# A change to a kernel

A Trainium2 kernel in Tile for eight cores. Each change is traced through the code before it is run; then its result is given, and at the end why.

## The inputs

From the reference program:

~~~python
kernel_name = 'mk_sandwich_d1_jaxref_r8_1efdc5'
~~~

The reference program's inputs, by name, type and shape, before any split over the cores:

~~~text
L0_attn_in_sequence_bwc: bfloat16 [2, 2048, 128]
L0_attn_projection_1nck: bfloat16 [1, 16, 128, 8]
L0_attn_halves: bfloat16 [16, 28]
L0_attn_diagonals_nk: bfloat16 [16, 8]
L0_attn_mixer_w: bfloat16 [128, 128]
L0_attn_mixer_b: bfloat16 [128]
L0_ffn_gate_w: bfloat16 [8, 128]
L0_ffn_beta: bfloat16 [8]
L0_ffn_gate_proj_w: bfloat16 [8, 128, 256]
L0_ffn_up_proj_w: bfloat16 [8, 128, 256]
L0_ffn_down_proj_w: bfloat16 [8, 256, 128]
L0_ffn_shared_gate_w: bfloat16 [1, 128, 256]
L0_ffn_shared_up_w: bfloat16 [1, 128, 256]
L0_ffn_shared_down_w: bfloat16 [1, 256, 128]
~~~

## The kernel

This version passes the check below.

~~~python
from contextlib import ExitStack
import ml_dtypes
import numpy as np
import concourse.bass as bass
from concourse import mybir
from concourse.libnrt import PhysicalAddress, get_dma_mask_from_physical
from concourse.replica_groups import logical_to_physical_core_id
A = mybir.AluOpType
F = mybir.ActivationFunctionType
X = mybir.AxisListType.X
bf = mybir.dt.bfloat16
f32 = mybir.dt.float32
E = mybir.EngineType
EPS = 1e-5
LAG = 16
KSEL = 2
CHUNKS = ((0,), (1,), (2,), (3,))
NC = len(CHUNKS)
TIE = 1e-6
def input_shard_spec():
    return {"L0_attn_in_sequence_bwc": ("core_a", ("core_b", "hbm"), None)}
def _consts():
    mask = np.kron(np.eye(16), np.ones((8, 8))).astype(np.float32)
    sym = np.zeros((8, 8, 36), np.float32)
    iu, ju = np.triu_indices(8, 1)
    for n, (i, j) in enumerate(zip(iu, ju)):
        sym[i, j, n] = 1
        sym[j, i, n] = 1
    for d in range(8):
        sym[d, d, 28 + d] = 1
    sym = np.tile(sym.reshape(8, 288), (16, 1))
    tie = np.tile(-TIE / 2 * np.arange(8, dtype=np.float32), (128, 1))
    s3 = np.zeros((128, 2), np.float32)
    s3[:, 1] = 1
    s3[1] = (1, -1)
    return np.concatenate([mask, sym, tie, s3], 1).astype(ml_dtypes.bfloat16)
def kernel(tc, ins, outs):
    nc = tc.nc
    x = ins["L0_attn_in_sequence_bwc"]
    out = outs[0]
    c1_d = nc.inline_tensor(_consts(), name="c1")
    V, S, P, T = nc.vector, nc.scalar, nc.gpsimd, nc.tensor
    mm = T.matmul
    with ExitStack() as es:
        sb = es.enter_context(tc.sbuf_pool(name="sb", bufs=1))
        wk = es.enter_context(tc.sbuf_pool(name="wk", bufs=2))
        fw = {
            n: es.enter_context(tc.sbuf_pool(name="f" + n, bufs=b)) for n, b in (("sg", 19), ("hh", 7), ("xet", 8))
        }
        psg = es.enter_context(tc.psum_pool(name="psg", bufs=2))
        psu = es.enter_context(tc.psum_pool(name="psu", bufs=2))
        psm = es.enter_context(tc.psum_pool(name="psm", bufs=2))
        psa = es.enter_context(tc.psum_pool(name="psa", bufs=1))
        es.enter_context(tc.manual_schedule(engines={E.PE, E.DVE, E.Activation, E.SP, E.Pool}))
        def pst(tag, shape, dt=f32):
            pool = {"pg": psg, "pu": psu, "pm": psm, "aa": psa, "ab": psa}[tag]
            return pool.tile(shape, dt, name=tag)
        def sbt(shape, dt, name):
            return sb.tile(shape, dt, name=name)
        def bc(ap, n):
            return ap.rearrange("p (t o) -> p t o", o=1).to_broadcast([128, ap.shape[1], n])
        xs = sbt([128, 4, 128], bf, "xs")
        nc.sync.dma_start(out=xs[:, 0:2], in_=x[0, 0:256].rearrange("(p t) c -> p t c", t=2))
        q = sbt([128, 16, 8], bf, "q")
        nc.sync.dma_start(out=q[:], in_=ins["L0_attn_projection_1nck"][0].rearrange("n c k -> c n k"))
        for i in range(2):
            nc.sync.dma_start(
                out=xs[64 * i : 64 * i + 64, 2:4],
                in_=x[0, 256:512].rearrange("(j a i) c -> i a j c", j=2, i=2)[i],
            )
        c1t = sbt([128, 426], bf, "c1t")
        nc.sync.dma_start(out=c1t[:], in_=c1_d[:, :])
        msk, sym, tie, s3 = c1t[:, 0:128], c1t[:, 128:416], c1t[:, 416:424], c1t[0:3, 424:426]
        hd = sbt([128, 36], bf, "hd")
        hv = ins["L0_attn_halves"][:, :].rearrange("n (o i) -> n o i", o=1).to_broadcast([16, 8, 28])
        dv = ins["L0_attn_diagonals_nk"][:, :].rearrange("n (o i) -> n o i", o=1).to_broadcast([16, 8, 8])
        nc.sync.dma_start(out=hd[:, 0:28], in_=hv)
        nc.sync.dma_start(out=hd[:, 28:36], in_=dv)
        gwt = sbt([128, 8], bf, "gwt")
        nc.sync.dma_start(out=gwt[:], in_=ins["L0_ffn_gate_w"][:, :].rearrange("e c -> c e"))
        wm = sbt([128, 128], bf, "wm")
        nc.sync.dma_start(out=wm[:], in_=ins["L0_attn_mixer_w"][:, :])
        bcol = sbt([128, 1], bf, "bcol")
        nc.sync.dma_start(out=bcol[:], in_=ins["L0_attn_mixer_b"][:].rearrange("(c o) -> c o", o=1))
        betat = sbt([128, 8], bf, "betat")
        nc.sync.dma_start(out=betat[:], in_=ins["L0_ffn_beta"][:].partition_broadcast(128))
        wg = sbt([128, 9, 256], bf, "wg")
        wu = sbt([128, 9, 256], bf, "wu")
        wd = sbt([128, 9, 2, 128], bf, "wd")
        nc.sync.dma_start(out=wg[:, 8], in_=ins["L0_ffn_shared_gate_w"][0])
        nc.sync.dma_start(out=wu[:, 8], in_=ins["L0_ffn_shared_up_w"][0])
        nc.sync.dma_start(out=wd[:, 8], in_=ins["L0_ffn_shared_down_w"][0].rearrange("(p j) h -> p j h", j=2))
        def load_experts(w, name, h):
            e = slice(h * 4, h * 4 + 4)
            pat = "e (p j) h -> p e j h" if w is wd else "e h m -> h e m"
            kw = {"j": 2} if w is wd else {}
            return nc.sync.dma_start(out=w[:, e], in_=ins[f"L0_ffn_{name}_proj_w"][e].rearrange(pat, **kw))
        warm = sbt([128, 128], bf, "warm")
        V.memset(warm[:], 0.5)
        idf = sbt([128, 128], f32, "idf")
        V.memset(idf[:], 0.0)
        P.affine_select(
            out=idf[:], in_=idf[:], compare_op=A.not_equal, fill=1.0, base=0,
            pattern=[[-1, 128]], channel_multiplier=1,
        )
        dum = sbt([128, 2], f32, "dum")
        V.memset(dum[:], 1.0)
        epst = sbt([128, 1], f32, "epst")
        V.memset(epst[:], EPS)
        nhalf = sbt([128, 4], f32, "nhalf")
        V.memset(nhalf[:], -0.5)
        S.activation(dum[:, 0:1], dum[:, 1:2], F.Sqrt)
        pid = nc.vector.partition_id()
        base = (pid // 4) * 4
        idt = sbt([128, 128], bf, "idt")
        V.tensor_copy(idt[:], idf[:])
        idb = idt[:]
        jg = sbt([128, 144], bf, "jg")
        V.tensor_scalar(jg[:, 0:128], idf[:], -1.0 / 128, None, A.add)
        jc = jg[:, 0:128]
        def keep_warm(tile, n):
            for _ in range(n):
                mm(tile, warm[:], warm[:], start=True, stop=True)
        dt0 = pst("ab", [128, 128])
        keep_warm(dt0[:], 18)
        cw = sbt([128, 4, 128], bf, "cw")
        P.memset(cw[:], 0.0)
        sall = sbt([128, 8, 8], f32, "sall")
        och = [sbt([128, len(ts), 128], bf, f"och{c}") for c, ts in enumerate(CHUNKS)]
        every = [sbt([(128, 64, 64)[i], 8, 2, 128], bf, f"ev{i}") for i in range(3)]
        cc = es.enter_context(
            tc.collective(
                replica_groups=[list(range(8))], shared_outs=[sall[:]] + [ev[:] for ev in every], sems=1 + NC
            )
        )
        xt = sbt([128, 4, 128], bf, "xt")
        st = sbt([128, 4, 6], f32, "st")
        mv = sbt([128, 4, 2], f32, "mv")
        for h in range(2):
            px = pst("pm", [128, 2, 128], bf)
            for i in range(2):
                T.transpose(px[:, i], xs[:, 2 * h + i], idb)
            if h == 0:
                S.copy(xt[:, 0:2], px[:])
                keep_warm(dt0[:], 5)
                qf = q[:].rearrange("c n k -> c (n k)")
                pq = pst("pu", [128, 128])
                mm(pq[:], jc, qf, start=True, stop=True)
                qhl = sbt([128, 2, 128], bf, "qhl")
                S.copy(qhl[:, 0], pq[:])
                pqt = pst("pu", [128, 128])
                mm(pqt[:], qf, jc, start=True, stop=True)
        S.copy(xt[:, 2:4], px[:])
        m1, v1 = mv[:, :, 0], mv[:, :, 1]
        v1e = sbt([128, 4], f32, "v1e")
        rr1 = sbt([128, 4], f32, "rr1")
        for h in range(2):
            ts = slice(2 * h, 2 * h + 2)
            V.bn_stats(st[:, 2 * h], xs[:, 2 * h])
            if h:
                V.tensor_tensor(qhl[:, 1], pq[:], qhl[:, 0], A.subtract)
            V.bn_stats(st[:, 2 * h + 1], xs[:, 2 * h + 1])
            for t in (2 * h, 2 * h + 1):
                V.bn_aggr(mv[:, t], st[:, t])
            V.tensor_scalar(v1e[:, ts], v1[:, ts], EPS, None, A.add)
            V.reciprocal(rr1[:, ts], v1e[:, ts])
        r1 = sbt([128, 4], f32, "r1")
        sd1 = sbt([128, 4], f32, "sd1")
        for ts in (slice(0, 2), slice(2, 4)):
            S.activation(r1[:, ts], rr1[:, ts], F.Sqrt)
        mp = sbt([128, 8, 36], bf, "mp")
        P.tensor_tensor(
            mp[:],
            sym.rearrange("p (j i) -> p j i", j=8),
            hd[:].rearrange("p (o i) -> p o i", o=1).to_broadcast([128, 8, 36]),
            A.mult,
        )
        pz = [pst("pg", [128, 2, 128]), pst("pg", [128, 1, 128]), pst("aa", [128, 1, 128])]
        zs = sbt([128, 4, 128], bf, "zs")
        for p, ts in zip((pz[:1], pz[1:]), ((0, 1), (2, 3))):
            for k in range(2):
                for t in ts:
                    mm(
                        p[(t - ts[0]) % len(p)][:, t if t < 2 else 0], xt[:, t], qhl[:, k],
                        start=(k == 0 and t != 1), stop=(k == 1 and t != 0),
                    )
        V.tensor_tensor(zs[:, 0:2], pz[0][:], bc(r1[:, 0:2], 128), A.mult)
        S.activation(zs[:, 2], pz[1][:, 0], F.Copy, scale=r1[:, 2:3])
        V.tensor_scalar(zs[:, 3], pz[2][:, 0], r1[:, 3:4], None, A.mult)
        S.activation(sd1[:], v1e[:], F.Sqrt)
        qct = sbt([128, 128], f32, "qct")
        S.copy(qct[:], pqt[:])
        sd3 = sbt([128, 4, 3], bf, "sd3")
        P.tensor_copy(sd3[:, :, 0], sd1[:])
        P.tensor_copy(sd3[:, :, 1], sd3[:, :, 0])
        P.tensor_tensor(sd3[:, :, 2], sd1[:], sd3[:, :, 0], A.subtract)
        keep_warm(dt0[:], 6)
        pt = pst("pm", [128, 128])
        for t in range(4):
            mm(pt[:], zs[:, t], zs[:, t], start=(t == 0), stop=(t == 3))
        keep_warm(dt0[:], 8)
        m8 = sbt([128, 8], f32, "m8")
        V.tensor_reduce(m8[:], mp[:], X, A.add)
        tm = sbt([128, 128], f32, "tm")
        V.tensor_tensor(tm[:], pt[:], msk, A.mult)
        sc = sbt([128, 8], f32, "sc")
        V.tensor_reduce(sc[:], tm[:].rearrange("p (n l) -> p l n", n=16), X, A.add)
        mbd = sbt([128, 16, 8], f32, "mbd")
        P.tensor_tensor(
            mbd[:],
            msk.rearrange("p (n l) -> p n l", n=16),
            m8[:].rearrange("p (o l) -> p o l", o=1).to_broadcast([128, 16, 8]),
            A.mult,
        )
        inc = cc.remote_dma_broadcast_einops(
            sall[:], sc[:], remote_sem=cc.sems[0], repeat="R p f -> S p R f"
        )
        cc.wait_inc(cc.sems[0], inc, acquire=[sall[:]])
        pgc = pst("pu", [128, 8])
        mm(pgc[:], jc, gwt[:], start=True, stop=True)
        S.activation(jg[:, 128:136], pgc[:], F.Copy, scale=0.5)
        V.scalar_tensor_tensor(jg[:, 136:144], pgc[:], 0.5, jg[:, 128:136], A.mult, A.subtract)
        psd = pst("aa", [3, 4, 128], bf)
        for t in range(4):
            T.transpose(psd[:, t], sd3[:, t], idb)
        sdt = sbt([3, 4, 128], bf, "sdt")
        S.copy(sdt[:], psd[:])
        e1 = sbt([128, 4], f32, "e1")
        P.tensor_scalar(e1[:], v1e[:], EPS, None, A.mult)
        bt = sbt([128, 8], f32, "bt")
        V.scalar_tensor_tensor(bt[:], betat[:], 0.5, tie, A.mult, A.add)
        pqm = pst("pu", [128, 128])
        mm(pqm[:], mbd[:].rearrange("p n l -> p (n l)"), qct[:], start=True, stop=True)
        keep_warm(dt0[:], 5)
        qmt = sbt([128, 128], f32, "qmt")
        S.copy(qmt[:], pqm[:])
        pw = pst("pu", [128, 136])
        mm(pw[:], wm[:], jg[:, 0:136], start=True, stop=False)
        mm(pw[:, 128:136], wm[:], jg[:, 136:144], start=False, stop=True)
        wma = sbt([128, 136], f32, "wma")
        S.copy(wma[:], pw[:])
        pb = pst("pu", [3, 136])
        s3f = sbt([3, 2], f32, "s3f")
        P.tensor_copy(s3f[:], s3)
        bh = sbt([3, 136], bf, "bh")
        b3c = bcol[:].to_broadcast([128, 3])
        mm(pb[:], b3c, jg[:, 0:136], start=True, stop=False)
        mm(pb[:, 128:136], b3c, jg[:, 136:144], start=False, stop=True)
        keep_warm(dt0[:], 3)
        S.copy(bh[:], pb[:])
        ssum = sbt([128, 8], f32, "ssum")
        ssum_i = V.tensor_reduce(ssum[:], sall[:, bass.ds(base, 4), :].rearrange("p r l -> p l r"), X, A.add)
        for h in range(2):
            for w, name in ((wg, "gate"), (wu, "up"), (wd, "down")):
                tc.add_manual_dep(
                    load_experts(w, name, h).ins,
                    ssum_i.ins.name,
                    mybir.DependencyInfo(mybir.DependencyClass.Sync, mybir.DependencyReason.DATA),
                    reason="exchange first",
                )
        sbd = sbt([128, 16, 8], f32, "sbd")
        V.tensor_tensor(
            sbd[:],
            msk.rearrange("p (n l) -> p n l", n=16),
            ssum[:].rearrange("p (o l) -> p o l", o=1).to_broadcast([128, 16, 8]),
            A.mult,
        )
        bs = sbt([3, 136], f32, "bs")
        V.tensor_scalar(bs[:], bh[:], s3f[:, 1:2], None, A.mult)
        b3 = sbt([3, 136], bf, "b3")
        V.scalar_tensor_tensor(b3[:], pb[:], s3f[:, 0:1], bs[:], A.mult, A.add)
        pv = pst("pm", [128, 136])
        mm(pv[:], sbd[:].rearrange("p n l -> p (n l)"), wma[:], start=True, stop=True)
        vv = sbt([128, 136], f32, "vv")
        S.copy(vv[:], pv[:])
        keep_warm(dt0[:], 6)
        pw2 = pst("pm", [128, 136])
        mm(pw2[:], qmt[:], vv[:], start=True, stop=True)
        pu_ = [pst(t, [128, 128]) for t in ("pg", "pu", "aa", "ab")]
        for t in range(4):
            mm(pu_[t][:], sdt[:, t], b3[:, 0:128], start=True, stop=False)
        dt2 = pst("pg", [128, 128])
        keep_warm(dt2[:], 3)
        w2 = sbt([128, 2, 136], bf, "w2")
        S.copy(w2[:, 0], pw2[:])
        V.tensor_tensor(w2[:, 1], pw2[:], w2[:, 0], A.subtract)
        pug = pst("pm", [128, 4, 8])
        for k in range(2):
            for t in range(4):
                mm(pu_[t][:], xt[:, t], w2[:, k, 0:128], start=False, stop=(k == 1))
        for t in range(4):
            for k in range(2):
                mm(pug[:, t], xt[:, t], w2[:, k, 128:136], start=(t == 0 and k == 0), stop=False)
        for t in range(4):
            mm(pug[:, t], sdt[:, t], b3[:, 128:136], start=False, stop=(t == 3))
        pxg = pst("pm", [128, 4, 8])
        for t in range(4):
            for k in range(2):
                mm(
                    pxg[:, t], xt[:, t], jg[:, 128 + 8 * k : 136 + 8 * k],
                    start=(t == 0 and k == 0), stop=(t == 3 and k == 1),
                )
        keep_warm(dt2[:], 20)
        ss = sbt([128, 4], f32, "ss")
        c2 = sbt([128, 4], f32, "c2")
        def square(t):
            ja = wk.tile([128, 128], f32, name="ja")
            S.activation(ja[:], pu_[t][:], F.Square, scale=128**-0.5, accum_out=ss[:, t : t + 1])
        def cov(t):
            jb = wk.tile([128, 128], f32, name="jb")
            V.scalar_tensor_tensor(
                jb[:], pu_[t][:], 1.0 / 64, xs[:, t], A.mult, A.mult, accum_out=c2[:, t : t + 1]
            )
        t4 = {n: sbt([128, 4], f32, n) for n in ("a4", "ra", "g1", "g2", "p4", "v3", "rv", "r2", "r3")}
        a4, ra, g1, g2, p4, v3, rv, r2, r3 = (t4[n] for n in ("a4", "ra", "g1", "g2", "p4", "v3", "rv", "r2", "r3"))
        xg, lg, lh, lr, lb, mx, sel, th = (
            sbt([128, 4, 8], f32, n) for n in ("xg", "lg", "lh", "lr", "lb", "mx", "sel", "th")
        )
        y1 = sbt([128, 4, 128], f32, "y1")
        x2 = sbt([128, 4, 128], bf, "x2")
        h, B = slice(0, 1), slice(1, 4)
        def make_y1(t):
            V.scalar_tensor_tensor(y1[:, t], pu_[t][:], r2[:, t : t + 1], xs[:, t], A.mult, A.add)
        def make_x2(eng, t):
            eng.tensor_scalar(x2[:, t], y1[:, t], m1[:, t : t + 1], r3[:, t : t + 1], A.subtract, A.mult)
        xb = [None] * NC
        def make_xt(c):
            pxt = pst("pg" if c == 0 else "pm", [128, 128], bf)
            T.transpose(pxt[:], x2[:, c], idb)
            if c == 0:
                keep_warm(dt2[:], 6)
            return pxt
        def make_xb(c, pxt=None):
            pxt = pxt or make_xt(c)
            xb[c] = sbt([128, 1, 128], bf, f"xb{c}")
            (V.tensor_copy if c < 1 else S.copy)(xb[c][:, 0], pxt[:])
        square(0)
        cov(2)
        V.tensor_tensor(a4[:, h], ss[:, h], e1[:, h], A.add)
        cov(3)
        V.reciprocal(ra[:, h], a4[:, h])
        square(1)
        square(2)
        S.activation(r2[:, h], ra[:, h], F.Sqrt)
        square(3)
        S.copy(xg[:], pxg[:])
        cov(0)
        V.scalar_tensor_tensor(g2[:, h], ss[:, h], ra[:, h], v1e[:, h], A.mult, A.add)
        cov(1)
        V.scalar_tensor_tensor(v3[:, h], c2[:, h], r2[:, h], g2[:, h], A.mult, A.add)
        V.tensor_tensor(a4[:, B], ss[:, B], e1[:, B], A.add)
        V.reciprocal(rv[:, h], v3[:, h])
        S.activation(r3[:, h], rv[:, h], F.Sqrt)
        V.reciprocal(ra[:, B], a4[:, B])
        S.activation(r2[:, B], ra[:, B], F.Sqrt)
        S.activation(dum[:, 0:1], dum[:, 1:2], F.Silu)
        P.tensor_tensor(g1[:, B], ss[:, B], ra[:, B], A.mult)
        P.tensor_tensor(g2[:, B], g1[:, B], v1e[:, B], A.add)
        make_y1(0)
        V.scalar_tensor_tensor(lg[:, 0], pug[:, 0], r2[:, h], xg[:, 0], A.mult, A.add)
        make_x2(V, 0)
        S.activation(th[:, 0], lg[:, 0], F.Tanh, scale=r3[:, h])
        V.tensor_tensor(p4[:, B], c2[:, B], r2[:, B], A.mult)
        V.scalar_tensor_tensor(lb[:, 0], lg[:, 0], r3[:, h], bt[:], A.mult, A.add)
        V.tensor_tensor(v3[:, B], p4[:, B], g2[:, B], A.add)
        for ts in (slice(1, 2), slice(2, 4)):
            P.tensor_tensor(r3[:, ts], v3[:, ts], nhalf[:, ts], A.pow)
        make_xb(0)
        V.max(mx[:, 0], lb[:, 0])
        V.tensor_tensor(lh[:, B], pug[:, B], bc(r2[:, B], 8), A.mult)
        V.tensor_scalar(sel[:, 0], lb[:, 0], mx[:, 0, 1:2], None, A.is_ge)
        make_y1(1)
        P.tensor_tensor(lg[:, B], lh[:, B], xg[:, B], A.add)
        P.tensor_tensor(lr[:, B], lg[:, B], bc(r3[:, B], 8), A.mult)
        P.tensor_tensor(
            lb[:, B], lr[:, B], bt[:].rearrange("p (o e) -> p o e", o=1).to_broadcast([128, 3, 8]), A.add
        )
        split = (((8,), (0, 1), (2, 3), (4, 5), (6, 7)), ((8, 0), (1, 2), (3, 4), (5, 6), (7,)))
        steps = [(c, es_) for c in range(NC) for es_ in split[c // 2]]
        steps[4], steps[5] = steps[5], steps[4]
        NS = len(steps)
        first = {c: min(n for n in range(NS) if steps[n][0] == c) for c in range(NC)}
        last = {c: max(n for n in range(NS) if steps[n][0] == c) for c in range(NC)}
        sgs, pus, xes, hhs = {}, {}, {}, {}
        acc = [None] * NC
        ct = sbt([128, 4, 128], bf, "ct")
        cbc = sbt([128, 8, 4, 128], bf, "cbc")
        def new(n, tile):
            c, es_ = steps[n]
            w = len(es_) * 2 * len(CHUNKS[c]) * 128
            return tile[:, 0:w].rearrange("p (k j t q) -> p k j t q", k=len(es_), j=2, t=len(CHUNKS[c]))
        def project(n, tag, w, rhs):
            pt_ = new(n, pst(tag, [128, 512]))
            for k, e in enumerate(steps[n][1]):
                for j in range(2):
                    mm(pt_[:, k, j], w[:, e, j::2], rhs[k], start=True, stop=True)
            return pt_
        def gate(n):
            c, es_ = steps[n]
            pg = project(n, "pg", wg, [xb[c][:]] * len(es_))
            sgs[n] = new(n, fw["sg"].tile([128, 512], bf, name="sg"))
            S.activation(sgs[n], pg, F.Silu)
        def up(n):
            pus[n] = project(n, "pm" if n > 8 and n % 3 == 0 else "pu", wu, xes[n])
        def hidden(n):
            hhs[n] = new(n, fw["hh"].tile([128, 512], bf, name="hh"))
            us = pus[n]
            if n == NS - 2:
                us = new(n, fw["hh"].tile([128, 512], bf, name="hh"))
                S.copy(us, pus[n])
                S.activation(dum[:, 0:1], dum[:, 1:2], F.Sqrt)
            V.tensor_tensor(hhs[n], sgs[n], us, A.mult)
        def by_pe(n):
            return 0 < n <= KSEL
        def scaled(n):
            c, es_ = steps[n]
            t0, nt = CHUNKS[c][0], len(CHUNKS[c])
            xes[n] = [xb[c][:]] * len(es_)
            routed = [e for e in es_ if e != 8]
            if not routed:
                return
            e0, ne = routed[0], len(routed)
            xet = fw["xet"].tile([128, ne, nt, 128], bf, name="xet")
            xin = xb[c][:].rearrange("p (o t) q -> p o t q", o=1).to_broadcast([128, ne, nt, 128])
            if by_pe(n) or n in (3, 5, 6, 7, 8):
                ps = pst("ab" if n == 2 else "pm", [128, ne, nt, 128])
                for k, e in enumerate(routed):
                    mm(
                        ps[:, k], idt[:, e : e + 1].to_broadcast([128, 128]), ct[:, t0 : t0 + nt],
                        start=True, stop=True,
                    )
            if by_pe(n):
                V.tensor_tensor(xet[:], ps[:], xin, A.mult)
            else:
                if n in (3, 5, 6, 7, 8):
                    S.copy(cbc[:, e0 : e0 + ne, t0 : t0 + nt], ps[:])
                P.tensor_tensor(xet[:], xin, cbc[:, e0 : e0 + ne, t0 : t0 + nt], A.mult)
            for k, e in enumerate(es_):
                if e != 8:
                    xes[n][k] = xet[:, e - e0]
        def spread(e, ts):
            nc.sync.dma_start(
                out=cbc[:, e, ts],
                in_=ct[e : e + 1, ts].rearrange("o (z t) q -> o z t q", z=1).to_broadcast(
                    [1, 128, ts.stop - ts.start, 128]
                ),
            )
        def down(n):
            c, es_ = steps[n]
            if n == first[c]:
                acc[c] = pst(("aa", "ab")[c % 2], [128, len(CHUNKS[c]), 128])
            for i in range(len(CHUNKS[c])):
                for k, e in enumerate(es_):
                    for j in range(2):
                        mm(
                            acc[c][:, i],
                            hhs[n][:, k, j, i],
                            wd[:, e, j],
                            start=(n == first[c] and i == 0 and k == 0 and j == 0),
                            stop=(n == last[c] and i == len(CHUNKS[c]) - 1 and k == len(es_) - 1 and j == 1),
                        )
        s4 = sbt([128, 4, 6], f32, "s4")
        v4 = sbt([128, 4, 2], f32, "v4")
        fc = sbt([128, 4, 128], f32, "fc")
        r4 = sbt([128, 4], f32, "r4")
        mr = sbt([128, 4], f32, "mr")
        ve = sbt([128, 4], f32, "ve")
        def norm(c, part):
            t = CHUNKS[c][0]
            col = slice(t, t + 1)
            if part == 0:
                V.bn_stats(s4[:, t], acc[c][:, 0])
            elif part == 1:
                V.bn_aggr(v4[:, t], s4[:, t])
            elif part == 2:
                V.tensor_scalar(ve[:, col], v4[:, t, 1:2], EPS, None, A.add)
            elif part == 3:
                P.tensor_tensor(r4[:, col], ve[:, col], nhalf[:, 0:1], A.pow)
            elif part == 4:
                S.activation(fc[:, t], acc[c][:, 0], F.Copy, scale=r4[:, col])
                S.activation(mr[:, col], v4[:, t, 0:1], F.Copy, scale=r4[:, col])
            elif c < 2:
                V.scalar_tensor_tensor(och[c][:, 0], fc[:, t], mr[:, col], y1[:, t], A.subtract, A.add)
            else:
                P.tensor_tensor(och[c][:, 0], fc[:, t], y1[:, t], A.add)
        out8 = out[:, :, :].rearrange("b (r n) h -> (b r) n h", r=4)
        def store(c):
            if c == 1:
                o = out8[:, 0:256].rearrange("r (p t) h -> p r t h", t=2)
            else:
                o = out8[:, 128 * c : 128 * c + 128].rearrange("r (a i) h -> a r i h", i=2)
            nc.sync.dma_start(out=o, in_=every[c - 1][:])
        def send(*cs):
            for arm in tc.SwitchCoreId([E.Pool, E.SP], n=128):
                r = arm.logical % 8
                phys = [
                    logical_to_physical_core_id(arm.logical - r + k, arm.node_id_4, trn_type="TRN2") for k in range(8)
                ]
                masks = [get_dma_mask_from_physical(p, phys[0]) for p in phys]
                home = PhysicalAddress.from_phys(phys[0], node_id=arm.node_id_4)
                total = sum(bin(m).count("1") for m in masks)
                for c in cs:
                    if c < 2:
                        pairs = [(every[0][:, r, c], och[c][:, 0])]
                    else:
                        pairs = [(every[c - 1][:, r, i], och[c][64 * i : 64 * i + 64, 0]) for i in range(2)]
                    for dst, src in pairs:
                        cc.remote_dma(
                            dst, src, remote_sem=cc.sems[1 + c],
                            pid=home.pnc, routing_id=home.rid, dma_engine_mask=masks[r],
                        )
                for c in cs:
                    if r == 0 and c > 0:
                        if c == 1:
                            cc.wait_inc(cc.sems[1], total, acquire=[every[0][:, :, 0]])
                        cc.wait_inc(
                            cc.sems[1 + c], total * (1 if c == 1 else 2),
                            acquire=[every[0][:, :, 1] if c == 1 else every[c - 1][:]],
                        )
                        store(c)
        def lead(n):
            return 5 if n < 6 else 4 if n < 10 else 3
        def downs(n):
            return range(n - 1, n) if 2 <= n < LAG else () if n == LAG else range(n - 2, n - 1) if n > LAG else ()
        def advance(n, xets):
            for k in range(xets + 1, min(n + 4 + (n >= last[1] + 2), NS - 1) + 1 if n >= 2 else 0):
                scaled(k)
                xets = k
            return xets
        scaled(0)
        gate(0)
        up(0)
        gate(1)
        V.scalar_tensor_tensor(cw[:, 0, 0:8], th[:, 0], 1.0, sel[:, 0], A.add, A.mult)
        make_x2(V, 1)
        pc = pst("pm", [128, 1, 128], bf)
        T.transpose(pc[:, 0], cw[:, 0], idb)
        V.tensor_scalar(ct[:, 0], pc[:, 0], 0.5, None, A.mult)
        make_y1(2)
        make_y1(3)
        gate(2)
        pxt = make_xt(1)
        make_xb(1, pxt)
        scaled(1)
        gate(3)
        for t in range(1, 4):
            V.max(mx[:, t], lb[:, t])
        hidden(0)
        V.tensor_tensor(sel[:, B], lb[:, B], mx[:, B, 1:2].to_broadcast([128, 3, 8]), A.is_ge)
        scaled(2)
        up(1)
        S.activation(th[:, B], lr[:, B], F.Tanh)
        V.scalar_tensor_tensor(cw[:, B, 0:8], th[:, B], 1.0, sel[:, B], A.add, A.mult)
        scaled(3)
        scaled(4)
        gate(4)
        scaled(5)
        gate(5)
        up(2)
        hidden(1)
        pc = pst("pm", [128, 3, 128], bf)
        for t in range(3):
            T.transpose(pc[:, t], cw[:, t + 1], idb)
        V.tensor_scalar(ct[:, B], pc[:], 0.5, None, A.mult)
        down(0)
        make_x2(P, 2)
        hidden(2)
        for e, t in ((6, 1), (7, 1), (0, 2), (1, 2), (2, 2), (3, 2), (4, 2), (5, 2)):
            spread(e, slice(t, 4))
        gates, xets = 5, 5
        for n in range(NS):
            if n == 9:
                make_xb(3)
            if n == 4:
                make_x2(P, 3)
            if n == last[0] + 3:
                norm(0, 2)
            if n > 4:
                xets = advance(n, xets)
            for c in range(3):
                if n == last[c] + 2:
                    norm(c, 0)
            if 2 <= n < NS - 1:
                up(n + 1)
                hidden(n + 1)
            if n <= 4:
                xets = advance(n, xets)
            if n == 4:
                make_xb(2)
            if n == last[0] + 2:
                norm(0, 1)
            if n == last[1] + 2:
                norm(1, 1)
                norm(1, 2)
                norm(1, 3)
            if n == last[1] + 4:
                norm(0, 5)
            if n == last[1] + 5:
                norm(1, 5)
                send(0, 1)
            if n == last[2] + 2:
                norm(2, 1)
                P.tensor_scalar(ve[:, 2:3], v4[:, 2, 1:2], EPS, None, A.add)
                norm(2, 3)
            if n == last[2] + 4:
                V.tensor_scalar(fc[:, 2], acc[2][:, 0], v4[:, 2, 0:1], r4[:, 2:3], A.subtract, A.mult)
                norm(2, 5)
            for k in downs(n):
                down(k)
            while gates < min(n + lead(n), NS - 1):
                gates += 1
                gate(gates)
            if n == last[0] + 3:
                norm(0, 3)
                norm(0, 4)
            if n == last[1] + 3:
                norm(1, 4)
        down(NS - 2)
        down(NS - 1)
        c = NC - 1
        norm(c, 0)
        norm(c, 1)
        S.activation(r4[:, 3:4], v4[:, 3, 1:2], F.Sqrt, bias=epst[:])
        V.tensor_scalar(fc[:, 3], acc[c][:, 0], v4[:, 3, 0:1], None, A.subtract)
        V.reciprocal(r4[:, 3:4], r4[:, 3:4])
        V.scalar_tensor_tensor(och[c][:, 0], fc[:, 3], r4[:, 3:4], y1[:, 3], A.mult, A.add)
        send(2, 3)
~~~

## The check

Each version is built for the chip and then run in the instruction-level simulator with its race detector on. The run must end, and the outputs must be finite and agree with the reference within bounds. A version can fail by a data race, a semaphore race, a deadlock, NaN or inf, wrong values, a read of memory that it has not written, or a refusal by the build. The simulator fills memory that was never written with NaN and refuses most reads of bytes that still belong to an earlier tile. Tile gives a tile its slot at its first write; tiles of one tag take their slots in the order in which the code first writes them, while other ready work may be reordered; a deadlock over slots is found when the kernel is built. The race detector takes semaphore waits and drains, with what follows from them, as order. Queue order serves between TensorE's matmuls and transposes, except in the row-tile case below; on another engine it does not order a compute instruction's write after an earlier compute instruction's read, whatever the distance. It also counts as data races, when nothing orders them, two engines on one PSUM bank and 32-partition quadrant, reads included; two matmuls from different row tiles of one tiling mode into one bank and quadrant; and two Pool instructions in which different Q7 cores both read or both write the same 16 partitions, the cores being counted from each operand's start partition. A wait on an engine's compute instruction covers its earlier compute instructions. Most reads of SBUF or PSUM bytes last written under another tensor's name are refused, padding included.

## Change 1, to the kernel above

~~~diff
--- before.py
+++ after.py
@@ -61,10 +61,10 @@
             return ap.rearrange("p (t o) -> p t o", o=1).to_broadcast([128, ap.shape[1], n])
         xs = sbt([128, 4, 128], bf, "xs")
         nc.sync.dma_start(out=xs[:, 0:2], in_=x[0, 0:256].rearrange("(p t) c -> p t c", t=2))
-        q = sbt([128, 16, 8], bf, "q")
-        nc.sync.dma_start(out=q[:], in_=ins["L0_attn_projection_1nck"][0].rearrange("n c k -> c n k"))
+        qn = sbt([16, 128, 8], bf, "qn")
+        nc.scalar.dma_start(out=qn[:], in_=ins["L0_attn_projection_1nck"][0])
         for i in range(2):
-            nc.sync.dma_start(
+            (nc.sync, nc.scalar)[i].dma_start(
                 out=xs[64 * i : 64 * i + 64, 2:4],
                 in_=x[0, 256:512].rearrange("(j a i) c -> i a j c", j=2, i=2)[i],
             )
@@ -136,21 +136,26 @@
         xt = sbt([128, 4, 128], bf, "xt")
         st = sbt([128, 4, 6], f32, "st")
         mv = sbt([128, 4, 2], f32, "mv")
-        for h in range(2):
-            px = pst("pm", [128, 2, 128], bf)
-            for i in range(2):
-                T.transpose(px[:, i], xs[:, 2 * h + i], idb)
-            if h == 0:
-                S.copy(xt[:, 0:2], px[:])
-                keep_warm(dt0[:], 5)
-                qf = q[:].rearrange("c n k -> c (n k)")
-                pq = pst("pu", [128, 128])
-                mm(pq[:], jc, qf, start=True, stop=True)
-                qhl = sbt([128, 2, 128], bf, "qhl")
-                S.copy(qhl[:, 0], pq[:])
-                pqt = pst("pu", [128, 128])
-                mm(pqt[:], qf, jc, start=True, stop=True)
+        q = sbt([128, 16, 8], bf, "q")
+        px = pst("pm", [128, 2, 128], bf)
+        for i in range(2):
+            T.transpose(px[:, i], xs[:, i], idb)
+        S.copy(xt[:, 0:2], px[:])
+        pqn = pst("pu", [128, 8, 16], bf)
+        for k in range(8):
+            T.transpose(pqn[:, k], qn[:, :, k], idt[0:16, 0:16])
+        px = pst("pm", [128, 2, 128], bf)
+        for i in range(2):
+            T.transpose(px[:, i], xs[:, 2 + i], idb)
+        keep_warm(dt0[:], 2)
+        qf = q[:].rearrange("c n k -> c (n k)")
+        pq = pst("pu", [128, 128])
+        mm(pq[:], jc, qf, start=True, stop=True)
+        qhl = sbt([128, 2, 128], bf, "qhl")
+        pqt = pst("pu", [128, 128])
+        mm(pqt[:], qf, jc, start=True, stop=True)
         S.copy(xt[:, 2:4], px[:])
+        S.copy(qhl[:, 0], pq[:])
         m1, v1 = mv[:, :, 0], mv[:, :, 1]
         v1e = sbt([128, 4], f32, "v1e")
         rr1 = sbt([128, 4], f32, "rr1")
@@ -160,6 +165,8 @@
             if h:
                 V.tensor_tensor(qhl[:, 1], pq[:], qhl[:, 0], A.subtract)
             V.bn_stats(st[:, 2 * h + 1], xs[:, 2 * h + 1])
+            if not h:
+                V.tensor_copy(q[:], pqn[:].rearrange("c k n -> c n k"))
             for t in (2 * h, 2 * h + 1):
                 V.bn_aggr(mv[:, t], st[:, t])
             V.tensor_scalar(v1e[:, ts], v1[:, ts], EPS, None, A.add)
~~~

### Trace

1. The hunks, in order.
 - Hunk 1a: `q` and its strided load are replaced by `qn`, [16, 128, 8] bf16, 2 KiB per partition in pool `sb`. It is loaded whole from `projection[0]` on the scalar queue.
 - Hunk 1b: the `xs[64:128, 2:4]` load moves to the scalar queue.
 - Hunk 2a: the `for h` loop is unrolled. `q` is now created here, without a DMA.
 - Hunk 2b: eight transposes of `qn[:, :, k]` write `pqn`, [128, 8, 16] bf16, tag `pu`.
 - Hunk 2c: the second `px` comes before the q matmuls, and the warm-up count goes from 5 to 2.
 - Hunk 2d: `pq` and `pqt`, tag `pu`, are read from `qf`. `S.copy(qhl[:, 0], pq[:])` moves after the second `xt` copy.
 - Hunk 3: in the vector loop, at h = 0 after the second `bn_stats`, `V.tensor_copy(q[:], pqn[:].rearrange("c k n -> c n k"))` is added.

2. Loads. The source [0] of `projection_1nck` is n, c, k = 16, 128, 8, the same shape as `qn`. The last dimension is contiguous, and the destination partition is dim 0. DMAs issued from ACT are hardware-generated plain copies, so this form is legal. The two halves of `xs[:, 2:4]` cover partitions 0–63 and 64–127 without overlap, and Tile orders their readers by semaphore. Nothing fails in this hunk.

3. Are the transposes of `qn` legal? The input `qn[:, :, k]` is 16 partitions by 128 elements at a step of 8 elements. The identity is `idt[0:16, 0:16]`, and both start at partition 0. The output `pqn[:, k]` is [128, 16] bf16, 32 bytes at offset 32k, for k = 0, 1, ..., 7 up to byte 256 of one bank. The Trainium skill's PSUM page says a 2-byte transpose writes pairs as 4-byte words. Sixteen elements from a 4-byte boundary form eight aligned words, so every element lands at its own address. These transposes clear the bank's bits but accumulate nothing. `idt` is written by `V.tensor_copy(idt[:], idf[:])` earlier in the code. The operands hold up.

4. Tag `pm`: the two `px` tiles take the two slots. The first is read by `S.copy(xt[:, 0:2], px[:])` before the name is rebound, and the second by `S.copy(xt[:, 2:4], px[:])` after it. The next `pm` tile is `pt`, which needs the first `px` released, and its reader stands earlier in the code. No trouble over these slots.

5. New writer of `q`: who writes its bytes before the first read? The old writer was the `nc.sync.dma_start(out=q[:], ...)` near the top, and it is gone. The only remaining writer is the added `V.tensor_copy(q[:], ...)`. It sits inside `for h in range(2):` of the statistics block, which follows `S.copy(qhl[:, 0], pq[:])`. The readers are `mm(pq[:], jc, qf, ...)` and `mm(pqt[:], qf, jc, ...)`, both earlier in the code. Tile builds its dependencies from the access history, in the order the code traces the instructions. At either matmul that history of `q` has no write, so no read-after-write edge can be formed. When the tensor_copy is traced, the history holds two reads, so the edges are write-after-read: the copy waits for both matmuls. The intended order is reversed.

6. Could the schedule put the copy first after all? `manual_schedule` names all five engines, but an engine's order does not turn a recorded write-after-read into a read-after-write between PE and DVE. The edges of step 5 remain. Had the run begun, the matmuls would have read a `q` that nothing had written.

7. Tag `pu`, with `bufs=2`, counted by hand. First writes follow code order:
 - `pqn` (first write: transpose k = 0) takes slot 0.
 - `pq` (first write: `mm(pq[:], jc, qf)`) takes slot 1.
 - `pqt` (first write: `mm(pqt[:], qf, jc)`) needs a slot that has been released.

 The release of `pqn` depends on all its accessors: the eight transposes and the `V.tensor_copy(q[:], pqn[:]...)` read. The release of `pq` depends on its last reader, `V.tensor_tensor(qhl[:, 1], pq[:], ...)`, which is in the h = 1 trip on DVE. Under manual order that comes after the tensor_copy of the h = 0 trip.

8. The edges together:
 - `mm(pqt)` waits for a `pu` slot, so for `pqn` (or, later, `pq`) to be released.
 - `pqn` is released only after `V.tensor_copy(q, pqn)`.
 - `V.tensor_copy(q, pqn)` waits for `mm(pqt)`, because that matmul's read of `q` is traced before this write.

 Taking slot 1 instead does not break the cycle: its release needs the h = 1 subtraction, queued behind the same tensor_copy. Both ways lead back to `mm(pqt)`. In the previous version `pq` and `pqt` were the first two `pu` tiles, with both slots free, and `q` was loaded in advance, so neither edge existed.

9. Remaining places. The moved `S.copy(qhl[:, 0], pq[:])` still stands before its readers, the subtraction at h = 1 and the `pz` matmuls. In `pqn[:].rearrange("c k n -> c n k")` the shape is [128, 16, 8], matching `q`, and DVE may read bf16 from PSUM at 2-byte alignment. The warm-up matmuls use tag `ab` and are unaffected. `qn` adds 2 KiB only on the allocation side, which is small.

10. Weighing. There are two faults with one root, the write of `q` traced after its reads. One is a read of unwritten `q` on PE, which would show in simulation as NaN or a refused read. The other is the cycle over the two `pu` slots, which exists on every schedule and is found when the kernel is built, before simulation. A refusal at trace time of the read without a writer is possible, but no printed line shows one. The forecast is that the build reports a deadlock over the `pu` slots; the unwritten read is the nearest alternative.

Verdict before the run: it deadlocks (chance of passing: 3 in 100).

### Result

The version deadlocked.

~~~text
concourse.bass_interp.DeadlockException: Deadlock detected!
Tile pu_225 (needed by I-226, InstMatmult from kernel.py::156) is waiting for a slot of tag 'pu' (without tag= or offset=, a tile's tag is its name) of pool 'psu' (bufs=2); all of that tag's slots are held by pu_208, pu_222.
If the tiles on a line above must be live at the same time, raise bufs= for their tag or give some of them another tag.
Core 0, ins I-233, InstTensorCopy from kernel.py::169 deadlocked waiting for instruction I-226, InstMatmult from kernel.py::156 to complete in instruction I-233
Core 0, ins I-234, InstBNStatsAggregate from kernel.py::171 deadlocked waiting for instruction I-233, InstTensorCopy from kernel.py::169 to start in instruction I-234
Core 0, ins I-235, InstBNStatsAggregate from kernel.py::171 deadlocked waiting for instruction I-234, InstBNStatsAggregate from kernel.py::171 to start in instruction I-235
Core 0, ins I-236, InstTensorScalarPtr from kernel.py::172 deadlocked waiting for instruction I-234, InstBNStatsAggregate from kernel.py::171 to complete in instruction I-236
Core 0, ins I-236, InstTensorScalarPtr from kernel.py::172 deadlocked waiting for instruction I-235, InstBNStatsAggregate from kernel.py::171 to complete in instruction I-236
Core 0, ins I-237, InstReciprocal from kernel.py::173 deadlocked waiting for instruction I-236, InstTensorScalarPtr from kernel.py::172 to complete in instruction I-237
Core 0, ins I-238, InstBNStats from kernel.py::164 deadlocked waiting for instruction I-237, InstReciprocal from kernel.py::173 to start in instruction I-238
Core 0, ins I-239, InstTensorTensor from kernel.py::166 deadlocked waiting for instruction I-238, InstBNStats from kernel.py::164 to start in instruction I-239
Core 0, ins I-240, InstBNStats from kernel.py::167 deadlocked waiting for instruction I-239, InstTensorTensor from kernel.py::166 to start in instruction I-240
Core 0, ins I-241, InstBNStatsAggregate from kernels/kernel.
~~~

## Trying a fix

Steps 5, 7 and 8 found this. I-226 at line 156 is `mm(pqt[:], qf, jc, ...)`, pu_225 is `pqt`, pu_208 and pu_222 are `pqn` and `pq`, and I-233 is the late copy into `q`. The repair must trace that copy after the `pqn` transposes and before both matmuls.

~~~diff
--- before.py
+++ after.py
@@ -145,4 +145,5 @@
         for k in range(8):
             T.transpose(pqn[:, k], qn[:, :, k], idt[0:16, 0:16])
+        V.tensor_copy(q[:], pqn[:].rearrange("c k n -> c n k"))
         px = pst("pm", [128, 2, 128], bf)
         for i in range(2):
@@ -166,6 +167,4 @@
                 V.tensor_tensor(qhl[:, 1], pq[:], qhl[:, 0], A.subtract)
             V.bn_stats(st[:, 2 * h + 1], xs[:, 2 * h + 1])
-            if not h:
-                V.tensor_copy(q[:], pqn[:].rearrange("c k n -> c n k"))
             for t in (2 * h, 2 * h + 1):
                 V.bn_aggr(mv[:, t], st[:, t])
~~~

The copy now needs only the eight transposes. It gives both matmuls a written `q` and frees the slot of `pqn` for `pqt`, so neither edge of the cycle remains. `pgc` later takes the slot of `pq`, free after the h = 1 subtraction. The remaining risk is the new 16-row transposes and the permuted bf16 read of PSUM, which no simulation has yet run; both look legal, so a pass is likely. Chance of passing: 91 in 100.

The patched version passed the check.

The pass confirms that the early copy clears the deadlock and that the transposes and permuted read satisfy the check; the patched version was not run on a chip. It cures the fault and keeps the change. The forecast's "neither edge of the cycle remains" is too wide: `pqt` still waits for the release of `pqn`. DVE's h = 0 `bn_stats` now stand behind the copy, which could also follow the second `px` transposes.

## Why change 1 failed

The deciding rule comes from the check's text: a tile gets its slot at its first write, and tiles of one tag are first written in code order. With two slots, the third tile of tag `pu` needs a release that does not depend on its own matmul. Before the change, a DMA filled `q` early, and `pq` and `pqt` were the first two `pu` tiles.

On a chip. The build stops while the instructions are being ordered, so no program exists and nothing reaches a chip.

The trace in hindsight. The decision came from steps 5, 7 and 8. Recounted per partition: `pqn` takes 8 × 16 × 2 = 256 bytes, `qn` 128 × 8 × 2 = 2 KiB, and the rearranged shape is [128, 16, 8]. One phrase of step 10 is too wide: the cycle does not exist "on every schedule". The subtraction into `qhl[:, 1]` reads `pq` and `qhl[:, 0]` and needs nothing from the copy into `q`, so a DVE order with the subtraction first could have freed the slot of `pq`. The cycle closes because `manual_schedule` holds DVE to the code's order, as step 7 says. The second fault named, the read of unwritten `q`, was not run, since ordering stopped first; the patched version does not have it, because its copy precedes both matmuls. The doubt about a refusal at trace time is settled: the deadlock was reported instead.

To carry over. When a loaded buffer becomes one computed through PSUM, check that its new write stands in the code before every reader. Then count the tag's tiles in first-write order against `bufs`, asking whether each release needs an instruction that waits on the tile still without a slot.
